# A change to a kernel

A Trainium2 kernel in raw Bass. Each change is traced through the code before it is run; then its result is given, and at the end why.

## The inputs

The reference program's inputs, by name, type and shape:

~~~text
L0_attn_states: float32 [4, 1024, 256]
L0_attn_Wq: float32 [256, 1024]
L0_attn_bq: float32 [1024]
L0_attn_Wk: float32 [256, 1024]
L0_attn_bk: float32 [1024]
L0_attn_Wv: float32 [256, 1024]
L0_attn_bv: float32 [1024]
L0_attn_Wo: float32 [1024, 256]
L0_attn_bo: float32 [256]
L0_ffn_wqkv: float32 [2, 256, 1536]
L0_ffn_q_scale: float32 [2, 64]
L0_ffn_k_scale: float32 [2, 64]
L0_ffn_wo: float32 [2, 512, 256]
L0_ffn_ln_g: float32 [2, 256]
L0_ffn_ln_b: float32 [2, 256]
L0_ffn_w1: float32 [2, 256, 1364]
L0_ffn_b1: float32 [2, 1364]
L0_ffn_w2: float32 [2, 682, 256]
L0_ffn_b2: float32 [2, 256]
L0_c: float32 [4, 256]
L0_wmod: float32 [256, 1536]
~~~

## The kernel

This version passes the check below. Parts that the changes do not touch are left out, as marked.

~~~python
import numpy as np
import concourse.bass as bass
from concourse import mybir
from contextlib import ExitStack
F32 = mybir.dt.float32
F32R = mybir.dt.float32r
F16 = mybir.dt.float16
ALU = mybir.AluOpType
ACT = mybir.ActivationFunctionType
AX = mybir.AxisListType
ds = bass.ds
P = 128
B, S, D = 4, 1024, 256
KT = D // P
NT = B * S // P
TB = S // P
H, DH = 16, 64
HP = H // 2
CH = 512
# ... lines 20 to 27 left out
def at(n):
    return n + CREDIT
def hold(eng, tick, *waits):
    for sem, value in waits:
        eng.wait_ge(sem, value)
    eng.sem_inc(tick, 1)
# ... lines 34 to 48 left out
def variance_steps(dve, chain, n, st, mean2, tmp, var, var_ready):
    dve.tensor_tensor(tmp[:, 0, :], st[:, :, 1], st[:, :, 4], ALU.subtract).then_inc(chain, 1)
    dve.tensor_tensor(tmp[:, 1, :], st[:, :, 2], st[:, :, 5], ALU.add).then_inc(chain, 1)
    dve.tensor_tensor(mean2, st[:, :, 1], st[:, :, 4], ALU.add).then_inc(chain, 1)
    dve.wait_ge(chain, n + 2)
    dve.tensor_tensor(tmp[:, 2, :], tmp[:, 0, :], tmp[:, 0, :], ALU.mult).then_inc(chain, 1)
    dve.tensor_scalar(tmp[:, 3, :], tmp[:, 1, :], 1.0 / D, EPS, ALU.mult, ALU.add).then_inc(chain, 1)
    dve.wait_ge(chain, n + 5)
    dve.scalar_tensor_tensor(var, tmp[:, 2, :], 0.25, tmp[:, 3, :], ALU.mult, ALU.add).then_inc(var_ready, 1)
    return n + 5
def phase_modulation_and_norm1(nc, io, scr, keep):
    with ExitStack() as ctx:
# ... lines 61 to 85 left out
        with nc.Block() as block:
# ... lines 87 to 127 left out
            def _(dve):
                dve.sem_inc(lo_done, CREDIT)
                def modulation_rows(b):
                    dve.wait_ge(row_mm, b + 1)
                    dve.tensor_copy(modB[:, b, 0:D], ps_row[:, 0, 0:D]).then_inc(row_ev, 1)
                    dve.tensor_scalar(modB[:, b, D:2 * D], ps_row[:, 0, D:2 * D], 1.0, None, ALU.add).then_inc(row_ev, 1)
# ... lines 134 to 140 left out
                    dve.scalar_tensor_tensor(modB[:, b, 2 * D:3 * D], gate[:, 0, 0:D], -1.0, gate[:, 1, 0:D],
                                             ALU.add, ALU.mult).then_inc(row_ev, 1)
                dve.wait_ge(exp_done, 1)
                dve.tensor_scalar(silu[:, 1], silu[:, 0], 1.0, None, ALU.add).then_inc(silu_done, 1)
# ... lines 145 to 157 left out
                dve.wait_ge(bn, NT)
# ... lines 159 to 162 left out
                dve.tensor_scalar(modT[:, 2:4, :], ps_mod[:, 2:4, :], 1.0, None, ALU.add).then_inc(mod_ev, 1)
# ... lines 164 to 171 left out
                dve.scalar_tensor_tensor(modT[:, 4:6, :].rearrange("p a b -> p (a b)"), gate[:, 0, 0:8], -1.0,
                                         gate[:, 1, 0:8], ALU.add, ALU.mult).then_inc(mod_ev, 1)
# ... lines 174 to 230 left out
def phase_attention(nc, io, scr, keep):
    with ExitStack() as ctx:
# ... lines 233 to 258 left out
        ps_s = [a.ps(f"at_ps_s{i}", [P, 2, CH]) for i in range(2)]
# ... lines 260 to 275 left out
        with nc.Block() as block:
# ... lines 277 to 311 left out
            def _(dve):
# ... lines 313 to 359 left out
                with dve.Fori(0, B) as b:
# ... lines 361 to 403 left out
                    for c in range(NC):
# ... lines 405 to 412 left out
                        dve.tensor_tensor(xio[:, tiles, :], xio[:, tiles, :],
                                          (ps_s[1], ps_o)[c][:].rearrange("p h (t d) -> p (h t) d", d=D), ALU.add).then_inc(x1_done, 1)
            @block.scalar
            def _(act):
# ... lines 417 to 421 left out
                def exps(it, u):
                    off = unit_offset(u)
                    act.wait_ge(sc_done, it * NU + u + 1)
                    act.wait_ge(p_lo_done, at(it * NU + u + 1 - P_RING))
                    act.activation(probs[u % P_RING][:, :, off:], ps_s[u % 2][:, :, off:], ACT.Exp,
                                   bias=shift[:], scale=SCORE_SCALE).then_inc(exp_done, 1)
# ... lines 428 to 452 left out
                with act.Fori(0, B) as b:
# ... lines 454 to 486 left out
                    for c in range(NC):
                        for m in range(KT):
# ... lines 489 to 491 left out
                            act.activation(y[:, m, :], (ps_s[1], ps_o)[c][:, m, :], ACT.Tanh, bias=bo[:, m:m + 1]).then_inc(y_done, 1)
            @block.tensor
            def _(pe):
                for s in (pv_done, pj_mm, yt_mm):
                    pe.sem_inc(s, CREDIT)
                def project(it, i, buf):
                    base = NPJ * (it + 1)
                    if i == 0:
                        pe.wait_ge(ld_hT, 32 * ((it + 1) // HP) + 32)
                        pe.wait_ge(wl_done, at(it + 2))
                        pe.wait_ge(vt_lo, at(it + 1))
                        pe.wait_ge(ct_lo, at(NC * it - 1))
                    elif i == 1:
                        pe.wait_ge(vt_hi, at(it + 1))
                        pe.wait_ge(ct_lo, at(NC * it))
                    elif i == 2:
                        pe.wait_ge(vt_lo, at(it + 2))
                    elif i == 3:
                        pe.wait_ge(vt_hi, at(it + 2))
                    else:
                        pe.wait_ge(pj_hi, at(base + i - 1))
                    projection(i, buf)
# ... lines 514 to 520 left out
                def values(part, base):
                    pe.wait_ge(pj_lo if part else pj_hi, at(base + NC))
                    for t in range(TB):
                        step = pe.transpose(ps_m16[1 - part][:, t, :, :].rearrange("p h d -> p (h d)"),
                                            vT[part][:, t * P:(t + 1) * P], ident16[:])
                    step.then_inc(vt_mm, 1)
                def scores(b, it, par, u):
                    if u == 1:
                        pe.wait_ge(x1_done, at(b * NC - 1))
                    pe.wait_ge(pj_lo, at(NPJ * it + (FIRST_PROJ if u < CT else NPJ)))
                    pe.wait_ge(exp_done, at(it * NU + u - 1))
                    unit_scores(par, u)
# ... lines 533 to 578 left out
                def output_T(b, c):
                    pe.wait_ge(yg_done, at(b * NC * KT + (c + 1) * KT))
                    for t in range(CT):
                        for m in range(KT):
                            step = pe.transpose((ps_s[1], ps_o)[c][:, t // 2, (t % 2) * D + m * P:(t % 2) * D + (m + 1) * P],
# ... lines 584 to 593 left out
                values(0, 0)
                values(1, 0)
                pe.wait_ge(pj_lo, at(FIRST_PROJ))
                unit_scores(0, 0)
                with pe.Fori(0, B) as b:
                    with pe.Fori(0, HP // 2) as j:
                        for par in range(2):
# ... lines 601 to 603 left out
                            scores(b, it, par, 1)
                            project(it, 0, buf)
                            scores(b, it, par, 2)
                            scores(b, it, par, 3)
                            project(it, 1, buf)
                            value_products(b, it, par, 0)
                            scores(b, it, par, 4)
                            scores(b, it, par, 5)
                            values(0, ahead)
                            value_products(b, it, par, 1)
                            values(1, ahead)
                            value_products(b, it, par, 2)
                            value_products(b, it, par, 3)
                            scores(b, it, par, 6)
                            scores(b, it, par, 7)
                            project(it, 2, buf)
                            value_products(b, it, par, 4)
                            project(it, 3, buf)
                            scores(b, it, par, 8)
                            scores(b, it, par, 9)
                            value_products(b, it, par, 5)
                            value_products(b, it, par, 6)
                            scores(b, it, par, 10)
                            scores(b, it, par, 11)
                            value_products(b, it, par, 7)
                            project(it, 4, buf)
                            value_products(b, it, par, 8)
                            project(it, 5, buf)
# ... lines 632 to 635 left out
                            scores(b, it + 1, 1 - par, 0)
# ... lines 637 to 639 left out
                    for c in range(NC):
                        pe.wait_ge(ct_lo, at((b + 1) * HP * NC - 1 + c))
                        for m in range(KT):
                            outs = slice(m * P, (m + 1) * P)
                            for hp in range(HP):
                                step = three_products(pe, (ps_s[1], ps_o)[c][:, m, :], wo_hi[:, hp, outs], wo_lo[:, hp, outs],
# ... lines 646 to 651 left out
def phase_output(nc, io, scr, keep):
    with ExitStack() as ctx:
        a = Allocator(nc, ctx)
        h, modB = keep["stream"], keep["modB"]
        x1 = a.sb("out_x1", [P, NT, D])
        gated, added, added_pool, stored = a.sems("out_", "gated added added_pool stored")
        ld = [a.sems("out_", f"ld{b}")[0] for b in range(B)]
        with nc.Block() as block:
# ... lines 660 to 670 left out
            def _(dve):
# ... lines 672 to 675 left out
                for b in range(B):
                    if b not in POOL_BATCHES:
# ... lines 678 to 680 left out
                        dve.tensor_tensor(part, part, x1[:, b * TB:(b + 1) * TB, :], ALU.add).then_inc(added, 1)
            @block.gpsimd
            def _(pool):
                for b in POOL_BATCHES:
# ... lines 685 to 687 left out
                    pool.tensor_tensor(part, part, x1[:, b * TB:(b + 1) * TB, :], ALU.add).then_inc(added_pool, 1)
L = 2
LH = 8
LP = LH // 2
INNER = LH * DH
# ... lines 693 to 696 left out
NCH = NT // CT
V_RING = 4
def phase_layers(nc, io, scr, keep):
    with ExitStack() as ctx:
# ... lines 701 to 712 left out
            opnd = Allocator(nc, shared).sb("ly_operands", [P, 9232], F32R)
# ... lines 714 to 720 left out
        mask = a.sb("ly_mask", [P, 2, 2, P])
        carry = a.sb("ly_carry", [P, 2, TB + 1], F32R)
        shifted = a.sb("ly_shifted", [P, NT, P])
        expo = a.sb("ly_expo", [P, LH])
        sq = a.sb("ly_sq", [P, 2, INNER])
        norm2 = a.sb("ly_norm2", [P, 2, 2, LH])
        rq = a.sb("ly_rq", [P, 2, LH])
# ... lines 728 to 732 left out
        sm = a.sb("ly_masked", [P, 2, 2, 2 * P])
# ... lines 734 to 739 left out
        on = a.sb("ly_on", [P, INNER])
# ... lines 741 to 748 left out
        qT, o = cut(o + o % 2, 2, LP, P, of=plain)
        kT, o = cut(o, LP, 2 * P, of=plain)
        oT, o = cut(o, LP, P, of=plain)
        wo, o = cut(o, LP, D, of=plain)
# ... lines 753 to 766 left out
        ps_qkv, ps_s, ps_pt, ps_misc, ps_pv = bank[0:3], bank[3:5], bank[5], bank[6], bank[7]
# ... lines 768 to 771 left out
        A_PIECE, F_PIECE = A_COLS // NCH, F_COLS // NT
        flat = sm[:].rearrange("p a b c -> p (a b c)")
        st0 = flat[:, 0:6 * NT].rearrange("p (n c) -> p n c", c=6)
        tmp0 = flat[:, 6 * NT:10 * NT].rearrange("p (c n) -> p c n", c=4)
        col0 = flat[:, 10 * NT:15 * NT].rearrange("p (c n) -> p c n", c=5)
        ld_x1 = [a.sems("ly_", f"ld_x1_{b}")[0] for b in range(B)]
        n0_bn, n0_chain, n0_var, n0_std, n0_norm, n0_xn, n0_scaled, n0_first, n0_added = a.sems(
            "ly_n0_", "bn chain var std norm xn scaled first added")
        names = ("ld_const ld_attn ld_ffn ld_wo shift_in const_done zeroed "
                 "w_hi_done w_lo_done rope_q aw_hi aw_done rope_next fw_hi fw_done "
# ... lines 782 to 795 stand in the diff
        def after(eng, name, n):
            eng.wait_ge(s[name], at(n))
        def nth(l, t):
            return l * NT + t
        def nth_rotated(l, t):
            return l * (NT + 1) + t
        def nth_projected(l, t):
            return l * (NT + 2) + t
        def nth_transposed(l, t):
            return l * (NT + 3) + t
        def nth_staged(l, t):
# ... lines 807 to 812 stand in the diff
            @block.sync
            def _(sp):
                for b in range(B):
# ... lines 816 to 818 left out
                sp.dma_start(mask[:], io["mask"]).then_inc(s["ld_const"], 16)
# ... lines 820 to 825 left out
                with sp.Fori(0, L) as l:
# ... lines 827 to 830 left out
                    sp.dma_start(f_raw[:, KT * 2 * HT * P:F_COLS].rearrange("p (k n) -> p k n", k=HT),
                                 io["w2"][l].rearrange("(k p) n -> p k n", p=P)).then_inc(s["ld_ffn"], 16)
                    sp.dma_start(lncol[:], io["ln_col"][l]).then_inc(s["ld_ffn"], 16)
# ... lines 834 to 840 stand in the diff
                        sp.dma_start(shifted[0:1, b * TB + 1:(b + 1) * TB, :],
                                     x[P - 1:P, b * TB:(b + 1) * TB - 1, P:D]).then_inc(s["shift_in"], 16)
                    hold(sp, s["tick"], (s["shift_in"], SHIFT_TICKS * l + 32 * B))
                    sp.sem_inc(s["shift_in"], 32)
                    hold(sp, s["tick"], (s["qkv_mm"], at(3 * (NT + 2) * (l + 1))))
                    hold(sp, s["tick"], (s["ra_done"], at(6 * (NT + 1) * (l + 1))))
                    load_attention((l + 1) % L)
            @block.gpsimd
            def _(pool):
                start(pool, POOL_SEMS)
                pool.memset(expo[:], -0.5).then_inc(s["const_done"], 1)
# ... lines 852 to 857 left out
                for b in range(1, B):
                    pool.wait_ge(n0_scaled, b + 1)
                    pool.tensor_tensor(x[:, b * TB:(b + 1) * TB, :], x[:, b * TB:(b + 1) * TB, :],
# ... lines 861 to 880 stand in the diff
                def inverse_deviation(l, c):
                    n = nth_norm(l, c)
                    hold(pool, s["tick"], (s["vr"], at(n + 1)), (s["nr"], at(n)))
                    pool.tensor_tensor(nrm[:, 1, :], nrm[:, 0, :], expo[:, 0:CT], ALU.pow).then_inc(s["pw2"], 1)
                def split_ffn_weights(l, t):
                    cols = ds(t * F_PIECE, F_PIECE)
                    hold(pool, s["tick"], (s["ld_ffn"], 80 * l + 80))
                    pool.tensor_copy(f_hi[:, cols], f_raw[:, cols]).then_inc(s["fw_hi"], 1)
                    hold(pool, s["tick"], (s["fw_hi"], at(nth(l, t) + 1)))
                    pool.tensor_tensor(f_lo[:, cols], f_raw[:, cols], f32(f_hi[:, cols]), ALU.subtract).then_inc(s["fw_done"], 1)
                def split_attention_weights(l, c):
                    cols = ds(c * A_PIECE, A_PIECE)
                    hold(pool, s["tick"], (s["ld_attn"], 48 * l + 96))
                    pool.tensor_copy(a_hi[:, cols], a_raw[:, cols]).then_inc(s["aw_hi"], 1)
                    hold(pool, s["tick"], (s["aw_hi"], at(l * NCH + c + 1)))
# ... lines 896 to 923 stand in the diff
                        pool.tensor_tensor(x[:, ds(c * CT, CT), :], x[:, ds(c * CT, CT), :],
                                           b2[:].unsqueeze(1).broadcast_to([P, CT, D]), ALU.add).then_inc(s["b2_done"], 1)
                        inverse_deviation(l, c + 1)
                        split_attention_weights(l, c)
                    for i in range(4):
                        pool.tensor_tensor(rope[:, i], rope[:, i], rows[:, i, :].unsqueeze(1).broadcast_to([P, TB, DH]),
                                           ALU.mult).then_inc(s["rope_next"], 1)
            @block.scalar
            def _(act):
                start(act, ACT_SEMS)
                for b in range(B):
                    tiles = slice(b * TB, (b + 1) * TB)
# ... lines 936 to 944 left out
                for i in range(2):
                    part = slice(i * A_COLS // 2, (i + 1) * A_COLS // 2)
                    act.activation(a_hi[:, part], a_raw[:, part], ACT.Copy).then_inc(s["w_hi_done"], 1)
                def stream_hi(l, t, par):
                    n = nth_transposed(l, t)
                    hold(act, s["tick"], (s["xT_mm"], at(n + 1)), (s["qkv_mm"], at(3 * nth_projected(l, t) - 3)), (s["ca_out"], at(n - 1)))
                    act.activation(hT[:, par, 0, 0, 0:P], ps_misc[:, 0:P], ACT.Copy)
                    act.activation(hT[:, par, 0, 1, 1:P + 1], ps_misc[:, P:2 * P], ACT.Copy).then_inc(s["h_hi"], 1)
                def squares(l, t, i):
                    n = nth_projected(l, t)
                    hold(act, s["tick"], (s["qkv_mm"], at(3 * n + 2 + i)), (s["red_done"], at(2 * n + i - 1)))
                    act.activation(sq[:, i, :], ps_qkv[i][:], ACT.Square, scale=(1 / QK_SCALE, 1.0)[i]).then_inc(s["sq_done"], 1)
                def copy_queries(l, t, par):
                    hold(act, s["tick"], (s["qkT_mm"], at(2 * nth_rotated(l, t) + 1)))
                    act.activation(qT[:, par], ps_misc[:].rearrange("p (j q) -> p j q", j=LP), ACT.Copy).then_inc(s["qT_done"], 1)
                def copy_values(l, t, slot):
                    hold(act, s["tick"], (s["qkv_mm"], at(3 * nth_projected(l, t) + 1)))
                    act.activation(vv[:, slot, :], ps_qkv[2][:], ACT.Copy).then_inc(s["v_done"], 1)
                def exps(l, t, g, j, par):
                    hold(act, s["tick"], (s["nb_done"], at(nth_scores(l, t, j) + 1)))
                    for h in range(2):
                        step = act.activation(pr[:, j % 2, h, :], sm[:, j % 2, h, :], ACT.Exp,
                                              bias=small[:, j % 2, 1, h:h + 1], scale=rq[:, par, 2 * j + h:2 * j + h + 1],
# ... lines 968 to 979 stand in the diff
                    hold(act, s["tick"], (s["fT_mm"], at(n + 1)), (s["f_lo"], at(n)))
                    for k in range(KT):
# ... lines 982 to 992 left out
                def u_high(n, i):
                    hold(act, s["tick"], (s["uf_done"], at(n + i + 1)), (s["y_mm"], at(n)))
                    act.activation(uT[:, 0, i, :], uf[:, i % 2, :], ACT.Copy).then_inc(s["u_hi"], 1)
                with act.Fori(0, L) as l:
                    after(act, "y_mm", HT * NCH * l)
                    after(act, "f_lo", nth_norm(l, 0))
                    stream_hi(l, 0, 0)
                    squares(l, 0, 0)
                    squares(l, 0, 1)
                    copy_values(l, 0, 0)
                    copy_queries(l, 0, 0)
                    stream_hi(l, 1, 1)
                    squares(l, 1, 0)
                    squares(l, 1, 1)
                    copy_values(l, 1, 1)
                    stream_hi(l, 2, 0)
                    with act.Fori(0, B) as b, act.Fori(0, TB // 2) as jj:
# ... lines 1010 to 1030 stand in the diff
                    act.activation(warm[:], b1[:, 0:1], ACT.Gelu).then_inc(s["warmed"], 1)
                    chunk_full(l, 0)
                    chunk_hi(l, 0, 0)
# ... lines 1034 to 1048 left out
            def _(dve):
                start(dve, DVE_SEMS)
                def scale_batch(b):
# ... lines 1052 to 1055 left out
                    if b == 0:
                        dve.wait_ge(n0_scaled, 1)
                        dve.tensor_tensor(part, part, sb, ALU.add).then_inc(n0_first, 1)
                for b in range(B):
                    tiles = slice(b * TB, (b + 1) * TB)
# ... lines 1061 to 1079 left out
                for i in range(2):
                    part = slice(i * A_COLS // 2, (i + 1) * A_COLS // 2)
# ... lines 1082 to 1084 left out
                def stream_lo(l, t, par):
                    after(dve, "h_hi", nth_transposed(l, t) + 1)
                    dve.tensor_tensor(hT[:, par, 1, 0, 0:P], ps_misc[:, 0:P], f32(hT[:, par, 0, 0, 0:P]), ALU.subtract)
                    dve.tensor_tensor(hT[:, par, 1, 1, 1:P + 1], ps_misc[:, P:2 * P], f32(hT[:, par, 0, 1, 1:P + 1]),
                                      ALU.subtract).then_inc(s["h_lo"], 1)
# ... lines 1090 to 1096 stand in the diff
                                      ALU.max).then_inc(s["fl_done"], 1)
                def rotate(l, t, i, z, w):
                    cos, sin = rope[:, 2 * i, w, :], rope[:, 2 * i + 1, w, :]
                    zh = z.rearrange("p (h d) -> p h d", d=DH)
                    th = rt[:, i, :].rearrange("p (h d) -> p h d", d=DH)
                    half = DH // 2
                    dve.tensor_tensor(ra[:, i, :].rearrange("p (h d) -> p h d", d=DH), zh,
                                      cos.unsqueeze(1).broadcast_to([P, LH, DH]), ALU.mult).then_inc(s["ra_done"], 1)
                    for a0, b0 in ((0, half), (half, 0)):
                        dve.tensor_tensor(th[:, :, a0:a0 + half], zh[:, :, b0:b0 + half],
                                          sin[:, a0:a0 + half].unsqueeze(1).broadcast_to([P, LH, half]), ALU.mult).then_inc(s["ra_done"], 1)
                def rotate_q(l, t, w):
                    rotate(l, t, 0, ps_qkv[0][:], w)
                def rotate_k(l, t, w):
# ... lines 1111 to 1117 stand in the diff
                    after(dve, "qkT_mm", 2 * nth_rotated(l, t) + 2)
                    dve.tensor_copy(kT[:, :, par * P:(par + 1) * P],
                                    ps_qkv[2][:].rearrange("p (j q) -> p j q", j=LP)).then_inc(s["kT_done"], 1)
# ... lines 1121 to 1142 stand in the diff
                        after(dve, "ag", CT * n)
                        for t in range(CT):
                            dve.bn_stats(st[:, t, 0:6], x[:, where * CT + t, 0:P]).then_inc(s["bn"], 1)
                            dve.bn_stats(st[:, t, 6:12], shifted[:, where * CT + t, :]).then_inc(s["bn"], 1)
                    else:
                        after(dve, "bn", 2 * CT * (n + 1))
                        after(dve, "nr", n)
                        dve.sem_inc(s["tick"], 1)
# ... lines 1151 to 1153 left out
                        dve.tensor_scalar(nrm[:, 0, :], mv[:, :, 1], EPS, None, ALU.add).then_inc(s["vr"], 1)
                def chunk_normalise(l, c, where):
                    n = nth_norm(l, c)
                    after(dve, "pw2", n + 1)
# ... lines 1158 to 1160 left out
                    for t in range(CT):
                        for k, src in enumerate((x[:, where * CT + t, 0:P], shifted[:, where * CT + t, :])):
                            step = dve.tensor_scalar(xn[:, t, k * P:(k + 1) * P], src, nrm[:, 1, t:t + 1], nrm[:, 2, t:t + 1],
                                                     ALU.mult, ALU.add)
# ... lines 1165 to 1169 left out
                def hidden_full(n, i):
                    after(dve, "gl_done", n + i + 1)
                    after(dve, "u_lo", n + i - 1)
                    dve.scalar_tensor_tensor(uf[:, i % 2, :], bank[i % 2][:], b1[:, i:i + 1], gl[:, i % 2, :],
                                             ALU.add, ALU.mult).then_inc(s["uf_done"], 1)
                def hidden_lo(n, i):
                    after(dve, "u_hi", n + i + 1)
                    dve.tensor_tensor(uT[:, 1, i, :], uf[:, i % 2, :], f32(uT[:, 0, i, :]), ALU.subtract).then_inc(s["u_lo"], 1)
                with dve.Fori(0, L) as l:
                    after(dve, "f_lo", nth_norm(l, 0))
                    stream_lo(l, 0, 0)
                    after(dve, "rope_next", 4 * l)
                    squared_norms(l, 0, 0)
                    squared_norms(l, 0, 1)
# ... lines 1184 to 1188 left out
                    squared_norms(l, 1, 0)
                    squared_norms(l, 1, 1)
                    stream_lo(l, 2, 0)
                    after(dve, "msk", (NT // 2 + 1) * l)
                    dve.tensor_copy(mask[:, 0, 1, :], prev_mask[:, 0, :]).then_inc(s["msk"], 1)
                    after(dve, "msk", (NT // 2 + 1) * l + 1)
                    maxima(l, 0, nth(l, 0), 0, 0)
                    maxima(l, 0, nth(l, 0), 1, 0)
                    dve.sem_inc(s["tick"], 1)
                    with dve.Fori(0, B) as b, dve.Fori(0, TB // 2) as jj:
                        for par in range(2):
                            t = b * TB + jj * 2 + par
                            g = nth(l, t)
                            w = (jj * 2 + par + 1) % TB
# ... lines 1203 to 1224 stand in the diff
                    chunk_normalise(l, 0, 0)
                    chunk_lo(l, 0, 0)
                    after(dve, "fw_done", NT * (l + 1))
                    dve.sem_inc(s["tick"], 1)
                    with dve.Fori(0, NCH // 2) as cc:
                        for par in range(2):
# ... lines 1231 to 1252 left out
                            after(dve, "b2_done", ci + 1)
                            for i in range(2):
                                step = dve.tensor_tensor(x[:, ds(c * CT + 2 * i, 2), :], x[:, ds(c * CT + 2 * i, 2), :],
                                                         bank[6 + i][:].rearrange("p (t d) -> p t d", d=D), ALU.add)
                            step.then_inc(s["ya_done"], 1)
            @block.tensor
            def _(pe):
                start(pe, PE_SEMS)
                pe.wait_ge(s["zeroed"], B + 2)
                def stream_T(l, t, par):
                    after(pe, "xs_done", nth_staged(l, t) + 1)
                    after(pe, "h_lo", nth_transposed(l, t))
                    for k in range(KT):
                        step = pe.transpose(ps_misc[:, k * P:(k + 1) * P], xs[:, par, k * P:(k + 1) * P], ident[:])
                    step.then_inc(s["xT_mm"], 1)
# ... lines 1268 to 1273 stand in the diff
                    if i == 1:
                        after(pe, "kn_done", n)
                    cols = slice(i * INNER, (i + 1) * INNER)
                    for k in range(KT):
                        step = three_products(pe, ps_qkv[i][:], hT[:, par, 0, k, 0:P], hT[:, par, 1, k, 0:P],
                                              wqkv[0][:, k, cols], wqkv[1][:, k, cols], k == 0, k == KT - 1)
                    step.then_inc(s["qkv_mm"], 1)
                def qk_T(l, t, i):
                    after(pe, "add_done", 2 * nth_rotated(l, t) + i + 1)
                    for j in range(LP):
                        dst = (ps_misc, ps_qkv[2])[i]
# ... lines 1285 to 1300 stand in the diff
                                                pr[:, j % 2, h, slot * P:(slot + 1) * P], ident[:])
                    step.then_inc(s["pt_mm"], 1)
                def values(g, j, v_slots):
                    after(pe, "pt_done", LP * g + j + 1)
                    for h in range(2):
                        cols = slice((2 * j + h) * DH, (2 * j + h + 1) * DH)
                        for slot in range(2):
# ... lines 1308 to 1320 stand in the diff
                    step.then_inc(s["wo_mm"], 1)
                def chunk_T(l, c):
                    n = nth_norm(l, c)
# ... lines 1324 to 1329 left out
                def hidden(n, i, par):
                    after(pe, "uf_done", n + i - 1)
                    for gate in range(2):
                        cols = slice((gate * HT + i) * P, (gate * HT + i + 1) * P)
# ... lines 1334 to 1343 left out
                    step.then_inc(s["y_mm"], 1)
                after(pe, "w_lo_done", 2)
                with pe.Fori(0, L) as l:
# ... lines 1347 to 1353 stand in the diff
                    after(pe, "v_done", nth_projected(l, 0) + 1)
                    qk_T(l, 0, 1)
                    after(pe, "qT_done", nth_rotated(l, 0) + 1)
# ... lines 1357 to 1402 stand in the diff
                        for par in range(2):
                            c = cc * 2 + par
# ... lines 1405 to 1427 left out
def rope_tables():
    half = np.arange(0, DH, 2, dtype=np.float32)
    inv_freq = np.float32(1.0) / np.float32(10000.0) ** (half / np.float32(DH))
    t = np.arange(S, dtype=np.float32)
    freqs = np.concatenate([t[:, None] * inv_freq[None, :]] * 2, axis=-1)
    base = (half + np.float32(0.4 * DH)) / np.float32(1.4 * DH)
# ... lines 1434 to 1440 left out
def local_masks():
    q, k = np.arange(P)[:, None], np.arange(P)[None, :]
    own = np.where(k <= q, 0.0, MASKED).astype(np.float32)
    before = np.where(k >= q, 0.0, MASKED).astype(np.float32)
    none = np.full((P, P), MASKED, np.float32)
    mask = np.stack([np.stack([own, before], axis=1), np.stack([before, own], axis=1)], axis=1)
    return {"mask": mask, "prev_mask": np.stack([none] + [before] * (TB // 2 - 1), axis=1)}
def build(nc, io):
# ... lines 1449 to 1453 left out
    with ExitStack() as ctx:
# ... lines 1455 to 1462 left out
        keep["stream"] = a.sb("stream", [P, NT, D])
# ... lines 1464 to 1492 left out
~~~

## The check

Each version is built for the chip and then run in the instruction-level simulator with its race detector on. The run must end, and the outputs must be finite and agree with the reference within bounds. A version can fail by a data race, a semaphore race, a deadlock, NaN or inf, wrong values, a read of memory that it has not written, or a refusal by the build. The simulator fills memory that was never written with NaN and refuses most reads of bytes that still belong to an earlier tile.

## Change 1, to the kernel above

~~~diff
--- before.py
+++ after.py
@@ -782,14 +782,14 @@
                  "xT_mm qkv_mm sc_mm pt_mm pv_mm qkT_mm oT_mm wo_mm "
                  "h_hi ex_done sq_done pt_done oT_done qT_done v_done "
                  "mx_done nb_done h_lo rc_done on_done red_done fl_done ra_done kn_done kT_done xa_done msk "
-                 "kz_done ca_in ca_out pw_done add_done xs_done "
+                 "kz_done on_zeroed ca_in ca_out pw_done add_done xs_done "
                  "warmed bn ag vr nr xnd fT_mm ff_done f_hi f_lo gu_mm gl_done uf_done u_hi u_lo y_mm ya_done pw2 b2_done tick")
         s = dict(zip(names.split(), a.sems("ly_", names)))
         PE_SEMS = "xT_mm qkv_mm sc_mm pt_mm pv_mm qkT_mm oT_mm wo_mm fT_mm gu_mm y_mm"
         ACT_SEMS = "h_hi ex_done sq_done pt_done oT_done qT_done v_done w_hi_done warmed ff_done f_hi gl_done"
         DVE_SEMS = ("mx_done nb_done h_lo rc_done on_done red_done fl_done ra_done kn_done kT_done xa_done msk "
                     "w_lo_done rope_q bn ag vr nr xnd f_lo uf_done u_lo ya_done")
-        POOL_SEMS = "aw_hi aw_done rope_next fw_hi fw_done xs_done kz_done ca_in ca_out pw_done add_done u_hi pw2 b2_done"
+        POOL_SEMS = "aw_hi aw_done rope_next fw_hi fw_done xs_done kz_done on_zeroed ca_in ca_out pw_done add_done u_hi pw2 b2_done"
         def start(eng, which):
             for n in which.split():
                 eng.sem_inc(s[n], CREDIT)
@@ -807,6 +807,8 @@
             return l * (NT + 4) + t
         def nth_scores(l, t, j):
             return l * (LP * NT + 2) + LP * t + j
+        def nth_out(l, t):
+            return l * (NT + 1) + t + 1
         def nth_norm(l, c):
             return l * (NCH + 1) + c
         with nc.Block() as block:
@@ -834,7 +836,7 @@
                     sp.dma_start(b1[:], io["b1_col"][l]).then_inc(s["ld_ffn"], 16)
                     sp.dma_start(b2[:], io["ffn_b2"][l].partition_broadcast(P)).then_inc(s["ld_ffn"], 16)
                     for b in range(B):
-                        hold(sp, s["tick"], (s["xa_done"], at(l * NT + b * TB + TB)))
+                        hold(sp, s["tick"], (s["xa_done"], at(l * (NT + 1) + b * TB + TB + 1)))
                         if b:
                             hold(sp, s["tick"], (s["shift_in"], SHIFT_TICKS * l + 32 * b))
                         sp.dma_start(shifted[1:P, b * TB:(b + 1) * TB, :], x[0:P - 1, b * TB:(b + 1) * TB, P:D]).then_inc(s["shift_in"], 16)
@@ -861,20 +863,22 @@
                                        modB[:, b, 0:D].unsqueeze(1).broadcast_to([P, TB, D]), ALU.add).then_inc(n0_added, 1)
                 pool.wait_ge(n0_first, 1)
                 pool.wait_ge(n0_added, B - 1)
-                def carry_over(l, t, par, w):
+                def carry_in(l, t, par, w):
                     n = nth_transposed(l, t)
                     hold(pool, s["tick"], (s["qkv_mm"], at(3 * nth_projected(l, t) - 3)), (s["ca_out"], at(n)))
                     pool.tensor_copy(hT[:, par, :, 1, 0], f32(carry[:, :, ds(w, 1)]).rearrange("p a b -> p (a b)")).then_inc(s["ca_in"], 1)
-                    hold(pool, s["tick"], (s["h_lo"], at(n + 1)))
+                def carry_out(l, t, par, w):
+                    hold(pool, s["tick"], (s["h_lo"], at(nth_transposed(l, t) + 1)))
                     pool.tensor_copy(carry[:, :, ds(w + 1, 1)].rearrange("p a b -> p (a b)"), f32(hT[:, par, :, 1, P])).then_inc(s["ca_out"], 1)
                 def stage_tile(par, tile):
                     pool.tensor_copy(xs[:, par, :], x[:, tile, :]).then_inc(s["xs_done"], 1)
-                def inverse_norms(l, t, par, extra=0):
-                    n = nth_rotated(l, t)
-                    hold(pool, s["tick"], (s["fl_done"], at(2 * nth_projected(l, t) + 2)), (s["kn_done"], at(n)),
+                def inverse_query_norms(l, t, par, extra=0):
+                    hold(pool, s["tick"], (s["fl_done"], at(2 * nth_projected(l, t) + 1)),
                          (s["ex_done"], at(LP * (nth(l, t) - 1) + extra)))
+                    pool.tensor_tensor(rq[:, par, :], norm2[:, 0, 1, :], expo[:], ALU.pow).then_inc(s["pw_done"], 1)
+                def inverse_key_norms(l, t):
+                    hold(pool, s["tick"], (s["fl_done"], at(2 * nth_projected(l, t) + 2)), (s["kn_done"], at(nth_rotated(l, t))))
                     pool.tensor_tensor(rk[:], norm2[:, 1, 1, :], expo[:], ALU.pow).then_inc(s["pw_done"], 1)
-                    pool.tensor_tensor(rq[:, par, :], norm2[:, 0, 1, :], expo[:], ALU.pow).then_inc(s["pw_done"], 1)
                 def add_rotated(l, t, i):
                     hold(pool, s["tick"], (s["ra_done"], at(6 * nth_rotated(l, t) + 3 * i + 3)))
                     pool.tensor_tensor(ra[:, i, :], ra[:, i, :], rt[:, i, :], ALU.add).then_inc(s["add_done"], 1)
@@ -896,28 +900,37 @@
                     pool.tensor_tensor(a_lo[:, cols], a_raw[:, cols], f32(a_hi[:, cols]), ALU.subtract).then_inc(s["aw_done"], 1)
                 with pool.Fori(0, L) as l:
                     hold(pool, s["tick"], (s["ya_done"], at(NCH * l)))
+                    pool.memset(on[:], 0.0).then_inc(s["on_zeroed"], 1)
                     stage_tile(0, 0)
                     stage_tile(1, 1)
                     pool.memset(kT[:, :, P:2 * P], 0.0).then_inc(s["kz_done"], 1)
-                    carry_over(l, 0, 0, 0)
+                    carry_in(l, 0, 0, 0)
+                    carry_out(l, 0, 0, 0)
                     stage_tile(0, 2)
-                    inverse_norms(l, 0, 0, LP)
+                    inverse_query_norms(l, 0, 0, LP)
+                    inverse_key_norms(l, 0)
                     add_rotated(l, 0, 0)
                     add_rotated(l, 0, 1)
-                    carry_over(l, 1, 1, 1)
+                    carry_in(l, 1, 1, 1)
+                    carry_out(l, 1, 1, 1)
                     stage_tile(1, 3)
-                    inverse_norms(l, 1, 1)
-                    carry_over(l, 2, 0, 2)
+                    inverse_query_norms(l, 1, 1)
+                    inverse_key_norms(l, 1)
+                    carry_in(l, 2, 0, 2)
+                    carry_out(l, 2, 0, 2)
                     with pool.Fori(0, B) as b, pool.Fori(0, TB // 2) as jj:
                         for par in range(2):
                             t = b * TB + jj * 2 + par
+                            w = (jj * 2 + par + 3) % TB
                             add_rotated(l, t + 1, 0)
                             add_rotated(l, t + 1, 1)
                             hold(pool, s["tick"], (s["xT_mm"], at(nth_transposed(l, t + 3))))
                             stage_tile(par, (t + 4) % NT)
+                            carry_in(l, t + 3, 1 - par, w)
                             split_ffn_weights(l, t)
-                            carry_over(l, t + 3, 1 - par, (jj * 2 + par + 3) % TB)
-                            inverse_norms(l, t + 2, par)
+                            inverse_query_norms(l, t + 2, par)
+                            inverse_key_norms(l, t + 2)
+                            carry_out(l, t + 3, 1 - par, w)
                     inverse_deviation(l, 0)
                     with pool.Fori(0, NCH) as c:
                         hold(pool, s["tick"], (s["xnd"], at(nth_norm(l, c) + 1)))
@@ -968,12 +981,12 @@
                                               accum_out=sums[:, par, 2 * j + h:2 * j + h + 1])
                     step.then_inc(s["ex_done"], 1)
                 def copy_probs(g, j):
-                    if j == 2:
-                        after(act, "pv_mm", LP * g + j)
+                    after(act, "pv_mm", LP * g + j)
                     after(act, "pt_mm", LP * g + j + 1)
                     act.activation(pT[:], ps_pt[:], ACT.Copy).then_inc(s["pt_done"], 1)
-                def copy_out(g):
-                    hold(act, s["tick"], (s["oT_mm"], at(g + 1)), (s["wo_mm"], at(g)))
+                def copy_out(l, t):
+                    n = nth_out(l, t)
+                    hold(act, s["tick"], (s["oT_mm"], at(n + 1)), (s["wo_mm"], at(n)))
                     act.activation(oT.rearrange("p j q -> p (j q)"), ps_pv[:], ACT.Copy).then_inc(s["oT_done"], 1)
                 def chunk_full(l, c):
                     n = nth_norm(l, c)
@@ -1010,21 +1023,22 @@
                         for par in range(2):
                             t = b * TB + jj * 2 + par
                             g = nth(l, t)
+                            copy_out(l, t - 1)
                             exps(l, t, g, 0, par)
                             exps(l, t, g, 1, par)
                             copy_probs(g, 0)
+                            copy_probs(g, 1)
+                            exps(l, t, g, 2, par)
+                            exps(l, t, g, 3, par)
+                            copy_probs(g, 2)
                             copy_values(l, t + 2, (jj * 2 + par + 2) % V_RING)
-                            exps(l, t, g, 2, par)
-                            copy_probs(g, 1)
-                            copy_probs(g, 2)
-                            exps(l, t, g, 3, par)
                             copy_queries(l, t + 1, 1 - par)
+                            squares(l, t + 2, 0)
                             copy_probs(g, 3)
-                            squares(l, t + 2, 0)
+                            stream_hi(l, t + 3, 1 - par)
                             squares(l, t + 2, 1)
-                            stream_hi(l, t + 3, 1 - par)
-                            copy_out(g)
-                    after(act, "wo_mm", NT * (l + 1))
+                    copy_out(l, NT - 1)
+                    after(act, "wo_mm", (NT + 1) * (l + 1))
                     after(act, "sc_mm", (LP * NT + 2) * (l + 1))
                     after(act, "ca_out", (NT + 3) * (l + 1))
                     hold(act, s["tick"], (s["ld_ffn"], 80 * l + 80))
@@ -1090,7 +1104,7 @@
                 def squared_norms(l, t, i):
                     n = 2 * nth_projected(l, t) + i
                     after(dve, "sq_done", n + 1)
-                    after(dve, "pw_done", 2 * nth_projected(l, t))
+                    after(dve, "pw_done", n - 1)
                     dve.tensor_reduce(norm2[:, i, 0, :], sq[:, i, :].rearrange("p (h d) -> p h d", d=DH), AX.X, ALU.add).then_inc(s["red_done"], 1)
                     after(dve, "red_done", n + 1)
                     dve.tensor_scalar(norm2[:, i, 1, :], norm2[:, i, 0, :], (NORM_FLOOR / (QK_SCALE, 1.0)[i]) ** 2, None,
@@ -1111,7 +1125,7 @@
                     after(dve, "kn_done", nth_rotated(l, t) + 1)
                     rotate(l, t, 1, kn[:], w)
                 def normalise_keys(l, t):
-                    after(dve, "pw_done", 2 * nth_projected(l, t) + 1)
+                    after(dve, "pw_done", 2 * nth_projected(l, t) + 2)
                     dve.tensor_tensor(kn[:].rearrange("p (h d) -> p h d", d=DH), ps_qkv[1][:].rearrange("p (h d) -> p h d", d=DH),
                                       rk[:].unsqueeze(2).broadcast_to([P, LH, DH]), ALU.mult).then_inc(s["kn_done"], 1)
                 def copy_keys(l, t, par):
@@ -1121,22 +1135,28 @@
                 def maxima(l, t, g, j, par):
                     if j >= 2:
                         after(dve, "ex_done", LP * g + j - 1)
-                    hold(dve, s["tick"], (s["sc_mm"], at(nth_scores(l, t, j) + 1)))
+                    hold(dve, s["tick"], (s["sc_mm"], at(nth_scores(l, t, j | 1) + 1)))
+                    half = slice((j % 2) * 2 * P, (j % 2 + 1) * 2 * P)
                     for h in range(2):
-                        dve.tensor_tensor_reduce(sm[:, j % 2, h, :], ps_s[h][:, 0:2 * P], mask[:, par].rearrange("p a b -> p (a b)"),
+                        dve.tensor_tensor_reduce(sm[:, j % 2, h, :], ps_s[h][:, half], mask[:, par].rearrange("p a b -> p (a b)"),
                                                  1.0, -3.0e38, ALU.add, ALU.max, small[:, j % 2, 0, h:h + 1]).then_inc(s["mx_done"], 1)
                     after(dve, "mx_done", 2 * nth_scores(l, t, j) + 2)
                     dve.scalar_tensor_tensor(small[:, j % 2, 1, :], small[:, j % 2, 0, :], -1.0, rq[:, par, 2 * j:2 * j + 2],
                                              ALU.mult, ALU.mult).then_inc(s["nb_done"], 1)
-                def normalise_out(g, par):
+                def reciprocal_sums(g, par):
                     after(dve, "ex_done", LP * g + LP)
                     after(dve, "on_done", g)
                     dve.reciprocal(rsum[:], sums[:, par, :]).then_inc(s["rc_done"], 1)
+                def normalise_out(l, t):
+                    g = nth(l, t)
                     after(dve, "rc_done", g + 1)
                     after(dve, "pv_mm", LP * g + LP)
-                    after(dve, "oT_mm", g)
+                    after(dve, "oT_mm", nth_out(l, t - 1) + 1)
                     dve.tensor_tensor(on[:].rearrange("p (h d) -> p h d", d=DH), ps_pv[:].rearrange("p (h d) -> p h d", d=DH),
                                       rsum[:].unsqueeze(2).broadcast_to([P, LH, DH]), ALU.mult).then_inc(s["on_done"], 1)
+                def add_attended(l, t, tile):
+                    after(dve, "wo_mm", nth_out(l, t) + 1)
+                    dve.tensor_tensor(x[:, tile, :], x[:, tile, :], ps_misc[:, 0:D], ALU.add).then_inc(s["xa_done"], 1)
                 def chunk_statistics(l, c, step_no, where):
                     n = nth_norm(l, c)
                     if step_no == 0:
@@ -1203,22 +1223,23 @@
                             rotate_q(l, t + 1, w)
                             maxima(l, t, g, 2, par)
                             normalise_keys(l, t + 1)
+                            add_attended(l, t - 1, (t + NT - 1) % NT)
+                            maxima(l, t, g, 3, par)
                             rotate_k(l, t + 1, w)
                             if par == 1:
                                 m = (NT // 2 + 1) * l + b * (TB // 2) + jj + 1
                                 after(dve, "msk", m)
                                 dve.tensor_copy(mask[:, 0, 1, :], prev_mask[:, (jj + 1) % (TB // 2), :]).then_inc(s["msk"], 1)
                                 after(dve, "msk", m + 1)
-                            maxima(l, t, g, 3, par)
+                            squared_norms(l, t + 2, 0)
+                            reciprocal_sums(g, par)
                             copy_keys(l, t + 1, 1 - par)
-                            normalise_out(g, par)
                             stream_lo(l, t + 3, 1 - par)
+                            normalise_out(l, t)
                             maxima(l, t + 1, g + 1, 0, 1 - par)
-                            squared_norms(l, t + 2, 0)
+                            squared_norms(l, t + 2, 1)
                             maxima(l, t + 1, g + 1, 1, 1 - par)
-                            squared_norms(l, t + 2, 1)
-                            after(dve, "wo_mm", g + 1)
-                            dve.tensor_tensor(x[:, t, :], x[:, t, :], ps_misc[:, 0:D], ALU.add).then_inc(s["xa_done"], 1)
+                    add_attended(l, NT - 1, NT - 1)
                     hold(dve, s["tick"], (s["shift_in"], SHIFT_TICKS * l + 32))
                     chunk_statistics(l, 0, 0, 0)
                     chunk_statistics(l, 0, 1, 0)
@@ -1268,6 +1289,7 @@
                 def project(l, t, par, i):
                     n = nth_rotated(l, t)
                     if i == 2:
+                        after(pe, "h_lo", nth_transposed(l, t) + 1)
                         after(pe, "ca_in", nth_transposed(l, t) + 1)
                     if i == 0:
                         after(pe, "ra_done", 6 * n - 3)
@@ -1285,16 +1307,16 @@
                         step = pe.transpose(dst[:, j * P:(j + 1) * P], ra[:, i, j * P:(j + 1) * P], ident[:])
                     step.then_inc(s["qkT_mm"], 1)
                 def scores(l, t, j, par):
-                    after(pe, "mx_done", 2 * nth_scores(l, t, j))
+                    if j % 2 == 0:
+                        after(pe, "mx_done", 2 * nth_scores(l, t, j))
                     for h in range(2):
                         rws = slice(h * DH, (h + 1) * DH)
-                        step = pe.matmul(ps_s[h][:, 0:2 * P], qT[rws, par, j, :], kT[rws, j, :], start=True, stop=True,
+                        step = pe.matmul(ps_s[h][:, (j % 2) * 2 * P:(j % 2 + 1) * 2 * P], qT[rws, par, j, :], kT[rws, j, :], start=True, stop=True,
                                          skip_group_check=True)
                     step.then_inc(s["sc_mm"], 1)
                 def probs_T(g, j):
                     after(pe, "ex_done", LP * g + j + 1)
-                    if j == 2:
-                        after(pe, "pt_done", LP * g + j)
+                    after(pe, "pt_done", LP * g + j)
                     for slot in range(2):
                         for h in range(2):
                             step = pe.transpose(ps_pt[:, (2 * slot + h) * P:(2 * slot + h + 1) * P],
@@ -1308,13 +1330,12 @@
                             step = pe.matmul(ps_pv[:, cols], pT[:, (2 * slot + h) * P:(2 * slot + h + 1) * P], vv[:, v_slots[slot], cols],
                                              start=(j == 0 and h == 0 and slot == 0), stop=(slot == 1), skip_group_check=True)
                     step.then_inc(s["pv_mm"], 1)
-                def out_T(g):
-                    after(pe, "on_done", g + 1)
+                def out_T():
                     for j in range(LP):
                         step = pe.transpose(ps_pv[:, j * P:(j + 1) * P], on[:, j * P:(j + 1) * P], ident[:])
                     step.then_inc(s["oT_mm"], 1)
-                def project_out(g):
-                    after(pe, "oT_done", g + 1)
+                def project_out(l, t):
+                    after(pe, "oT_done", nth_out(l, t) + 1)
                     for k in range(LP):
                         step = pe.matmul(ps_misc[:, 0:D], oT[:, k, :], wo[:, k, :], start=(k == 0), stop=(k == LP - 1),
                                          skip_group_check=True)
@@ -1347,7 +1368,6 @@
                     after(pe, "ya_done", NCH * l)
                     stream_T(l, 0, 0)
                     after(pe, "aw_done", NCH * l)
-                    after(pe, "h_lo", nth_transposed(l, 0) + 1)
                     for i in (2, 0, 1):
                         project(l, 0, 0, i)
                     qk_T(l, 0, 0)
@@ -1357,46 +1377,49 @@
                     after(pe, "kT_done", nth_rotated(l, 0) + 1)
                     hold(pe, s["tick"], (s["ld_wo"], 16 * l + 16))
                     stream_T(l, 1, 1)
-                    after(pe, "h_lo", nth_transposed(l, 1) + 1)
                     for i in (2, 0, 1):
                         project(l, 1, 1, i)
                     stream_T(l, 2, 0)
                     after(pe, "kz_done", l + 1)
                     scores(l, 0, 0, 0)
                     scores(l, 0, 1, 0)
+                    after(pe, "on_zeroed", l + 1)
+                    out_T()
                     with pe.Fori(0, B) as b, pe.Fori(0, TB // 2) as jj:
                         for par in range(2):
                             t = b * TB + jj * 2 + par
                             g = nth(l, t)
                             this, before = (jj * 2 + par) % V_RING, (jj * 2 + par + V_RING - 1) % V_RING
                             v_slots = (this, before) if par == 0 else (before, this)
+                            project(l, t + 2, par, 2)
+                            project_out(l, t - 1)
                             probs_T(g, 0)
                             scores(l, t, 2, par)
-                            project(l, t + 2, par, 2)
+                            scores(l, t, 3, par)
                             values(g, 0, v_slots)
                             probs_T(g, 1)
                             project(l, t + 2, par, 0)
-                            scores(l, t, 3, par)
+                            after(pe, "xa_done", nth_out(l, t - 1) + 1)
+                            qk_T(l, t + 1, 0)
+                            values(g, 1, v_slots)
                             probs_T(g, 2)
-                            values(g, 1, v_slots)
-                            after(pe, "xa_done", g)
-                            qk_T(l, t + 1, 0)
+                            project(l, t + 2, par, 1)
+                            probs_T(g, 3)
+                            values(g, 2, v_slots)
+                            after(pe, "qT_done", nth_rotated(l, t + 1) + 1)
+                            stream_T(l, t + 3, 1 - par)
                             after(pe, "v_done", nth_projected(l, t + 2) + 1)
                             qk_T(l, t + 1, 1)
-                            values(g, 2, v_slots)
-                            probs_T(g, 3)
-                            project(l, t + 2, par, 1)
                             values(g, 3, v_slots)
-                            after(pe, "qT_done", nth_rotated(l, t + 1) + 1)
                             after(pe, "kT_done", nth_rotated(l, t + 1) + 1)
-                            stream_T(l, t + 3, 1 - par)
                             scores(l, t + 1, 0, 1 - par)
-                            out_T(g)
                             scores(l, t + 1, 1, 1 - par)
-                            after(pe, "h_lo", nth_transposed(l, t + 3) + 1)
-                            project_out(g)
+                            after(pe, "on_done", g + 1)
+                            out_T()
+                    after(pe, "h_lo", nth_transposed(l, NT + 2) + 1)
+                    project_out(l, NT - 1)
                     hold(pe, s["tick"], (s["sq_done"], at(2 * (NT + 2) * (l + 1))),
-                         (s["nb_done"], at((LP * NT + 2) * (l + 1))), (s["xa_done"], at(NT * (l + 1))))
+                         (s["nb_done"], at((LP * NT + 2) * (l + 1))), (s["xa_done"], at((NT + 1) * (l + 1))))
                     chunk_T(l, 0)
                     hold(pe, s["tick"], (s["fw_done"], at(NT * (l + 1))))
                     with pe.Fori(0, NCH // 2) as cc:
~~~

### Trace

**1. The diff in order.**
- Names: semaphore `on_zeroed`, put in `POOL_SEMS`.
- `nth_out(l,t) = l*(NT+1)+t+1`; SP's `xa_done` count moves to it.
- Pool: `carry_over` split into `carry_in`/`carry_out`. `inverse_norms` split, with `rq` now before `rk`. `on` is zeroed per layer, loop reordered.
- ACT: `copy_probs` always waits `pv_mm`; `copy_out` is one tile late; loop reordered.
- DVE: `pw_done` counts, `maxima` on bank halves, `reciprocal_sums` split off, `add_attended` one tile late.
- PE: `h_lo` wait inside `project`, `scores` in two halves of `ps_s`, `probs_T` always waits `pt_done`, a leading `out_T()`, loop reordered.

**2. Counts of the delayed output.** NT=32, so one layer makes 33 of `oT_mm`, `oT_done`, `wo_mm`, `xa_done`.
- Layer 0: `nth_out(0,-1)=0`, `nth_out(0,31)=32`. Layer 1 starts at 33.
- `copy_out(l,-1)` waits `oT_mm` 33l+1, which the preamble `out_T()` supplies, and `wo_mm` 33l.
- SP for b=0 waits `xa_done` 9: the dummy plus tiles 0 to 7. For b=3 it waits 33.
- ACT's end `wo_mm` (NT+1)(l+1) and PE's `xa_done` (NT+1)(l+1) match.
- `on_done` still counts 32 per layer and is still waited by `nth`. The counts agree.

**3. What does the dummy tile read and write?** Pool runs `pool.memset(on[:], 0.0)` after `ya_done` NCH*l. For l=1 that follows every earlier read and write of `on`, through `y_mm`. PE waits `after(pe, "on_zeroed", l + 1)`; Pool's credit comes from `POOL_SEMS`.
- DVE first writes `on` after `oT_mm` `nth_out(l,-1)+1`, hence after those transposes.
- `wo` is loaded: PE held `ld_wo` 16l+16.
- The product is zero, and `add_attended(l,-1,31)` adds zero to `x[:,31,:]`.
- Who else touches tile 31? Pool stages it at t=27, behind `xT_mm`, which PE issues after its `xa_done` wait. The real addition comes through `wo_mm`. Finite and ordered.

**4. `ps_misc` (bank 6).** Iteration t on PE:
- `project(t+2,2)` waits `h_lo` of t+2, so both readers of the stream transpose are done.
- `project_out(t-1)` writes; `add_attended` reads. PE waits `xa_done` `nth_out(t-1)+1` before `qk_T(t+1,0)`.
- `copy_queries` reads; PE waits `qT_done` before `stream_T(t+3)`.
- Last trip: `after(pe, "h_lo", nth_transposed(l, NT + 2) + 1)` precedes `project_out(l, NT-1)`.

Every hand-over has its wait.

**5. `ps_s` halves: can PE write one half while VectorE reads the other?** The Trainium skill's PSUM page makes that a collision even for disjoint columns.
- `maxima(j)` waits `sc_mm` for `j | 1`, so both scores of a pair have landed.
- `scores` with even j waits `mx_done` 2*`nth_scores(l,t,j)`: for t=0, j=2 that is 4, both earlier maxima. For t+1, j=0 it is all eight of tile t.
- The odd j follows on the same queue, and VectorE stays out until both are done.
- Last trip: `maxima(l,32,0)` waits 130l+130, exactly the layer's total.

Does the second `start=True` damage the first half? The page says that bits are cleared and data kept; neither half accumulates. Columns 256 to 511 end at the 2 KiB bank edge. Head 0 stays in one bank and row tile, head 1 in the other.

**6. `ps_pv`, `ps_pt`, `pT`, `pr`.**
- `values(g,0)` follows `project_out(t-1)`, which waited `oT_done`, so `copy_out` has read the bank.
- `normalise_out` waits `pv_mm` 4g+4; `out_T()` waits `on_done` g+1.
- `probs_T(j)` waits `pt_done` 4g+j; `copy_probs(j)` waits `pv_mm` 4g+j. One buffer, guarded both ways.
- `exps(2)` and `exps(3)` overwrite `pr` after `copy_probs(0)` and `(1)` waited `pt_mm`.
- `sm` and `small`: `maxima(t+1,0)` follows `reciprocal_sums`, which waited for all exps.

Closed.

**7. Norms.** Pool's `pw_done` number 2n+1 is now `rq` and 2n+2 is `rk`.
- `squared_norms(t,i)` waits 2n+i-1. For i=0 that is the previous `rq`; for i=1 the previous `rk`. These are the readers of `norm2[:, i]`.
- `normalise_keys` waits 2n+2, so `rq` is ready for the later `maxima` too.
- `rq[:, par]` for t+2 waits `ex_done` 4(g+1): all exps of tile t.
- `rk` waits `kn_done` of the previous tile.

**8. `ps_qkv` and `hT`.** Bank 2: `project(t+2,2)`, `copy_values`, then PE waits `v_done`, `qk_T(t+1,1)`, `copy_keys`, and PE waits `kT_done` before leaving the iteration. At t=0, is tile 1's `copy_values` done before `project(2,2)`? That project waits `h_lo` of tile 2, behind `stream_hi(l,2,0)`, which ACT issues after `copy_values(l,1,1)`; the skill's tensor engine page calls ACT strict FIFO. Banks 0 and 1 keep their `ra_done` and `kn_done` waits. `carry_in` writes column 0, disjoint from `stream_hi`; it waits for the projections of t+1, which read that buffer, and for `ca_out` of t+2. `stream_hi(t+3)` waits `ca_out` through t+1. Nothing is open.

**9. Does the new order close a cycle?** Middle trip:
- PE starts with `h_lo` and `ca_in` of t+2, both from trip t-1. ACT's `copy_out(t-1)` needs only the `out_T()` PE has issued.
- DVE: `maxima(2)` needs scores 2 and 3, issued before `values(0)`, plus `exps(0)`. Then come `normalise_keys` (Pool's previous trip) and `add_attended`. PE passes `xa_done`.
- ACT `exps(2)`, `exps(3)` follow maxima 2 and 3; neither needs PE past its `xa_done` wait. `copy_probs(2)` needs `values(1)` and `probs_T(2)`.
- `probs_T(3)` needs `copy_probs(2)`; `copy_probs(3)` needs `values(2)`; each comes earlier.
- `squared_norms(t+2,0)` needs ACT `squares(t+2,0)`, behind `copy_queries`, whose transpose is issued.
- `stream_lo(t+3)` needs `stream_hi`, behind `copy_probs(3)`. `normalise_out` needs `values(3)`, which needs only that copy.
- `copy_keys` needs `qk_T(t+1,1)`, fed by `rotate_k` and Pool's `add_rotated`.
- Pool's `inverse_key_norms(t+2)` needs `squared_norms(t+2,1)`, behind `maxima(t+1,0)`, whose two scores precede the `on_done` wait. `carry_out(t+3)` then finds `h_lo`.

First trip: `copy_out(l,-1)` waits for PE's preamble only. No cycle.

**10. Remaining places.** The mask update sits after `maxima(3)` of an odd tile and waits `m + 1` before the next even tile. `vv` slot (t+2)%4 was last used by tile t-1. `copy_keys` follows `sc_mm` of j=3. `add_attended` has one PSUM input, and `on` is SBUF. DVE preamble lines 1184 to 1188 and the overlay of `oT` are left out.

**11. Weighing.** No fault was found. The riskiest new access is VectorE reading half a `ps_s` bank that PE fills in pairs; `nth_scores(l, t, j | 1) + 1` with the even-j `mx_done` wait closes it. The forecast is a pass, with some doubt for counts in unseen lines.

Verdict before the run: it passes the check (chance of passing: 86 in 100).

### Result

The version passed the check. It also gave the right result on a Trainium2 chip.

## Why change 1 passed

A near version failed with a data race:

~~~text
RaceCondition: Single-core race (core 0)
READ(ly_operands) without proper synchronization with prior op WRITE(ly_operands) which is Activation instruction #1012, but this READ is only synchronized with Activation instructions through #1010.
Prior Instruction I-3689 : ACT Activation out=[dt.float32r@ly_operands_set:[[9232, 128], [1, 128]]] in=[dt.float32@ly_ps6_set:[[512, 128], [1, 128]], 0, 1, 0] func=ActivationFunctionType.Copy 
[cut]
~~~

From that version to this one:

~~~diff
--- before.py
+++ after.py
@@ -1290,4 +1290,5 @@
                     n = nth_rotated(l, t)
                     if i == 2:
+                        after(pe, "h_lo", nth_transposed(l, t) + 1)
                         after(pe, "ca_in", nth_transposed(l, t) + 1)
                     if i == 0:
@@ -1336,5 +1337,4 @@
                 def project_out(l, t):
                     after(pe, "oT_done", nth_out(l, t) + 1)
-                    after(pe, "h_lo", nth_transposed(l, t + 3) + 1)
                     for k in range(LP):
                         step = pe.matmul(ps_misc[:, 0:D], oT[:, k, :], wo[:, k, :], start=(k == 0), stop=(k == LP - 1),
@@ -1369,5 +1369,4 @@
                     stream_T(l, 0, 0)
                     after(pe, "aw_done", NCH * l)
-                    after(pe, "h_lo", nth_transposed(l, 0) + 1)
                     for i in (2, 0, 1):
                         project(l, 0, 0, i)
@@ -1379,5 +1378,4 @@
                     hold(pe, s["tick"], (s["ld_wo"], 16 * l + 16))
                     stream_T(l, 1, 1)
-                    after(pe, "h_lo", nth_transposed(l, 1) + 1)
                     for i in (2, 0, 1):
                         project(l, 1, 1, i)
@@ -1419,4 +1417,5 @@
                             after(pe, "on_done", g + 1)
                             out_T()
+                    after(pe, "h_lo", nth_transposed(l, NT + 2) + 1)
                     project_out(l, NT - 1)
                     hold(pe, s["tick"], (s["sq_done"], at(2 * (NT + 2) * (l + 1))),
~~~

The easiest break is `project(l, t + 2, par, 2)`, which now opens the trip. It reads `hT[:, par, 0, ...]`, written by ACT in `stream_hi`, and `hT[:, par, 1, ...]`, written by DVE in `stream_lo`. Its `ca_in` wait does not cover them: `carry_in` of tile t+2 holds on `ca_out` only through tile t+1, hence `h_lo` only through t+1. The added `after(pe, "h_lo", nth_transposed(l, t) + 1)` closes this; `stream_lo` waits for `h_hi`, so one wait covers both engines.

Before the change, `h_lo` of t+3 stood just before `project_out(g)` at the end of the trip, ahead of the next trip's projections. The near version kept that wait inside `project_out`. With `project_out(l, t - 1)` placed after `project(l, t + 2, par, 2)`, as here, it came too late for a layer's first trip. On later trips the `on_done` wait at the end of the trip before already covers the operands, because DVE issues `normalise_out(l, t)` after `stream_lo(l, t + 3, 1 - par)`.

The message fits: a read of `ly_operands`, ordered with Activation only through #1010, meets write #1012, a Copy from `ly_ps6` with a 128-wide output. That is likely one copy of `stream_hi`; the likely reader is PE in `project`, though the message is cut before naming it.

The rule, that a cross-engine read needs a wait covering its writer, is the message's; the missing order comes from the code.

The trace in hindsight. The forecast was right. Step 4 decided it by naming the `h_lo` wait in `project(t+2,2)`, but used it for `ps_misc`; step 8 used it for bank 2. Neither stated the `hT` read after its writers, which the near version shows to be the real risk, and step 11 named `ps_s` instead.

Step 9, "needs only the `out_T()` PE has issued": incomplete, though harmless; `copy_out` also holds on `wo_mm` `at(n)`, but that product stands ahead of the `out_T()` in PE's own order. The same applies to "waits for PE's preamble only".

Step 9, "which needs only that copy": false; ahead of `values(g, 3, v_slots)` PE also waits `qT_done`, `v_done`, and `add_done` in `qk_T(l, t + 1, 1)`. No cycle follows.

Step 10 leaves unseen DVE preamble lines open; the simulator run met no fault there.

To carry over. When a matmul is moved ahead of another step in a software-pipelined loop, check whether the wait covering its operands sat inside or before that other step, and whether its remaining waits reach the same tile or only the one before.
